# A change to a kernel

A Trainium2 kernel in Tile. Each change is traced through the code before it is run; then its result is given, and at the end why.

## The kernel

This version passes the check below.

~~~python
from contextlib import ExitStack
import concourse.bass as bass
import concourse.tile as tile
from concourse import mybir
from concourse.bass import ds
from concourse.masks import make_identity
from concourse._compat import with_exitstack
F32 = mybir.dt.float32
I32 = mybir.dt.int32
U32 = mybir.dt.uint32
AF = mybir.ActivationFunctionType
ALU = mybir.AluOpType
AX = mybir.AxisListType
PSUM = bass.MemoryType.PSUM
DRAM = bass.MemoryType.DRAM
DVE = mybir.EngineType.DVE
P = 128
LN_EPS = 1e-5
NORM_EPS = 1e-12
GRP = 4
def n_chunks(items, bins):
    return (items + bins * (P - 1)) // P
@with_exitstack
def gps_kernel(ctx: ExitStack, tc: tile.TileContext, x, src, dst, ew, wqkvT, bqkv, wprojT, bproj,
               temp, gate_w, gate_b, wpack, b2, gamma, beta, out):
    nc = tc.nc
    N, C = x.shape
    H = temp.shape[1]
    D = C // H
    NE = gate_w.shape[1]
    ROW = wpack.shape[1]
    KC = C // P
    FF = next(f for f in range(P, 8192, P) if KC * f + (f // P) * C + f // P == ROW)
    NF = FF // P
    EP, EC = src.shape
    NT = (N + P - 1) // P
    CHE = n_chunks(EP * EC, NT)
    CHM = n_chunks(2 * N, NE)
    SCALE = float(D) ** 0.25
    ND = D // 2 + 1
    NQ = ND * D
    FW = NQ + D + 1
    NB = (FW + P - 1) // P
    HH = H // 2
    V1 = D + 1
    HPB = 512 // (NB * V1)
    assert C == KC * P and NQ == (NB - 1) * P + D and FW <= NB * P
    def rows_of(t):
        return min(P, N - t * P)
    groups = [list(range(g, min(g + GRP, NT))) for g in range(0, NT, GRP)]
    def rows_dma(eng, dram, sb, g, store):
        full = [t for t in g if rows_of(t) == P]
        if full:
            d = dram[full[0] * P:(full[-1] + 1) * P, :].rearrange("(t p) c -> p t c", p=P)
            s = sb[:, :len(full), :]
            eng.dma_start(d, s) if store else eng.dma_start(s, d)
        for t in g:
            r = rows_of(t)
            if r < P:
                d, s = dram[t * P:t * P + r, :], sb[:r, t - g[0], :]
                eng.dma_start(d, s) if store else eng.dma_start(s, d)
    const = ctx.enter_context(tc.tile_pool(name="const", bufs=1))
    dram = ctx.enter_context(tc.tile_pool(name="dram", bufs=1, space=DRAM))
    big = ctx.enter_context(tc.tile_pool(name="big", bufs=1))
    xn_d = dram.tile([N, C], F32, name="xn_d")
    es_d = dram.tile([P * CHE, 4], I32, name="es_d")
    xs_d = dram.tile([P * CHM, C], F32, name="xs_d")
    ys_d = dram.tile([P * CHM, C], F32, name="ys_d")
    ident = const.tile([P, P], F32, name="ident")
    make_identity(nc, ident)
    ones = const.tile([P, P], F32, name="ones")
    nc.vector.memset(ones, 1.0)
    before = const.tile([P, P], F32, name="before")
    nc.gpsimd.affine_select(out=before, in_=ones, pattern=[[1, P]], base=0, channel_multiplier=-1,
                            compare_op=ALU.is_gt, fill=0.0)
    iota = const.tile([P, P], F32, name="iota")
    nc.gpsimd.iota(iota, pattern=[[1, P]], base=0, channel_multiplier=0,
                   allow_small_or_imprecise_dtypes=True)
    pidx = const.tile([P, 1], F32, name="pidx")
    nc.gpsimd.iota(pidx, pattern=[[0, 1]], base=0, channel_multiplier=1,
                   allow_small_or_imprecise_dtypes=True)
    zeros = const.tile([P, 512], F32, name="zeros")
    nc.vector.memset(zeros, 0.0)
    def sort_slots(pool, ps_pool, binf, np_, m, nb, nch, slot):
        jidx = pool.tile([P, nch], F32, name="jidx")
        nc.gpsimd.iota(jidx, pattern=[[1, nch]], base=0, channel_multiplier=0,
                       allow_small_or_imprecise_dtypes=True)
        none = pool.tile([P, m], F32, name="none")
        nc.vector.memset(none, 0.0)
        cnt = pool.tile([P, nb], F32, name="cnt")
        for b in range(nb):
            hot = pool.tile([P, m], I32, name="hot", bufs=2)
            nc.vector.tensor_scalar(hot[:np_], binf, float(b), None, op0=ALU.is_equal)
            nc.vector.tensor_reduce(cnt[:np_, b:b + 1], hot[:np_], AX.X, ALU.add)
        tot = ps_pool.tile([P, nb], F32, name="sort_ps")
        nc.tensor.matmul(tot, ones[:np_, :], cnt[:np_, :], start=True, stop=True)
        nci = pool.tile([P, nb], I32, name="nci")
        nc.vector.tensor_scalar(nci, tot, float(P - 1), None, op0=ALU.add)
        nc.vector.tensor_scalar(nci, nci, 7, None, op0=ALU.logical_shift_right)
        nchunk = pool.tile([P, nb], F32, name="nchunk")
        nc.vector.tensor_copy(nchunk, nci)
        cend = pool.tile([P, nb], F32, name="cend")
        nc.vector.tensor_tensor_scan(cend, nchunk, zeros[:, :nb], 0.0, op0=ALU.add, op1=ALU.add)
        base = pool.tile([P, nb], F32, name="base")
        nc.vector.tensor_sub(base, cend, nchunk)
        pre = ps_pool.tile([P, nb], F32, name="sort_ps")
        nc.tensor.matmul(pre[:np_], before[:np_, :np_], cnt[:np_, :], start=True, stop=True)
        nc.vector.scalar_tensor_tensor(base[:np_], base[:np_], float(P), pre[:np_], op0=ALU.mult,
                                       op1=ALU.add)
        nc.vector.tensor_scalar(base[:np_], base[:np_], -1.0, None, op0=ALU.add)
        nc.vector.memset(slot, 0.0)
        for b in range(nb):
            hot = pool.tile([P, m], I32, name="hot", bufs=2)
            nc.vector.tensor_scalar(hot[:np_], binf, float(b), None, op0=ALU.is_equal)
            seen = pool.tile([P, m], F32, name="seen", bufs=2)
            nc.vector.tensor_tensor_scan(seen[:np_], hot[:np_], none[:np_],
                                         base[:np_, b:b + 1], op0=ALU.add, op1=ALU.add)
            nc.vector.copy_predicated(slot, hot[:np_], seen[:np_])
        col = ps_pool.tile([P, 1], F32, name="sort_ps")
        nc.tensor.matmul(col[:nb], cend[0:1, :], ones[0:1, 0:1], start=True, stop=True)
        cendc = pool.tile([P, 1], F32, name="cendc")
        nc.vector.tensor_copy(cendc[:nb], col[:nb])
        past = pool.tile([P, nch], F32, name="past")
        nc.vector.tensor_scalar(past[:nb], jidx[:nb], cendc[:nb], None, op0=ALU.is_ge)
        for j in range(0, nch, 512):
            w = min(512, nch - j)
            ps = ps_pool.tile([P, 512], F32, name="sort_ps")
            nc.tensor.matmul(ps[:, :w], ones[:nb, :], past[:nb, j:j + w], start=True, stop=True)
            yield j, w, ps
    nodes = ctx.enter_context(ExitStack())
    edge = nodes.enter_context(tc.tile_pool(name="edge", bufs=1))
    boff = edge.tile([1, CHE], I32, name="boff")
    erow = edge.tile([P, EC], I32, name="erow")
    zed = edge.tile([P, CHE * 4], I32, name="sorted", tag="sorted")
    nc.gpsimd.memset(zed, 0)
    nc.sync.dma_start(es_d.rearrange("(p j) k -> p (j k)", p=P), zed)
    load = edge.tile([P, EC, 4], I32, name="load", tag="sorted")
    with tc.tile_pool(name="sort", bufs=1) as sp, tc.tile_pool(name="sort_p", bufs=2, space=PSUM) as spp:
        srci = sp.tile([P, EC], I32, name="srci")
        dsti = sp.tile([P, EC], I32, name="dsti")
        ewf = sp.tile([P, EC], F32, name="ewf")
        nc.sync.dma_start(srci[:EP], src)
        nc.sync.dma_start(dsti[:EP], dst)
        nc.sync.dma_start(ewf[:EP], ew)
        bini = sp.tile([P, EC], I32, name="bini")
        nc.vector.tensor_scalar(bini[:EP], srci[:EP], 7, None, op0=ALU.logical_shift_right)
        binf = sp.tile([P, EC], F32, name="binf")
        nc.vector.tensor_copy(binf[:EP], bini[:EP])
        nc.vector.tensor_scalar(bini[:EP], srci[:EP], P - 1, None, op0=ALU.bitwise_and)
        nc.vector.tensor_copy(load[:EP, :, 0], dsti[:EP])
        nc.vector.tensor_copy(load[:EP, :, 1].bitcast(F32), bini[:EP])
        nc.vector.tensor_copy(load[:EP, :, 2].bitcast(F32), ewf[:EP])
        nc.vector.memset(load[:EP, :, 3], 0)
        slot = sp.tile([P, EC], F32, name="slot")
        for j, w, ps in sort_slots(sp, spp, binf[:EP], EP, EC, NT, CHE, slot[:EP]):
            nc.vector.tensor_scalar(boff[:, j:j + w], ps[0:1, :w], float(NT - 1), float(C),
                                    op0=ALU.min, op1=ALU.mult)
        sloti = sp.tile([P, EC], I32, name="sloti")
        nc.vector.tensor_copy(sloti[:EP], slot[:EP])
        lane = sp.tile([P, EC], I32, name="lane")
        nc.vector.tensor_scalar(lane[:EP], sloti[:EP], P - 1, None, op0=ALU.bitwise_and)
        nc.vector.tensor_scalar(sloti[:EP], sloti[:EP], 7, None, op0=ALU.logical_shift_right)
        nc.vector.scalar_tensor_tensor(erow[:EP], lane[:EP], float(CHE), sloti[:EP], op0=ALU.mult,
                                       op1=ALU.add)
    scattered = []
    for c in range(EC):
        i = nc.gpsimd.indirect_dma_start(
            out=es_d, out_offset=bass.IndirectOffsetOnAxis(ap=erow[:EP, c:c + 1], axis=0),
            in_=load[:EP, c, :], in_offset=None)
        tc.declare_no_dep(i.ins, group="edges", reason="each edge has a slot of its own")
        tc.add_to_no_dep_group("edges", i.ins)
        scattered.append(i)
    wq = const.tile([P, KC, 3 * C], F32, name="wq")
    nc.sync.dma_start(wq, wqkvT.rearrange("(k p) f -> p k f", p=P))
    wp = const.tile([P, KC, C], F32, name="wp")
    nc.sync.dma_start(wp, wprojT.rearrange("(k p) f -> p k f", p=P))
    gw = const.tile([P, KC, NE], F32, name="gw")
    nc.sync.dma_start(gw, gate_w.rearrange("(k p) f -> p k f", p=P))
    b2s = const.tile([NE, C], F32, name="b2s")
    nc.sync.dma_start(b2s, b2)
    def row_bcast(v, n, name):
        t = const.tile([P, n], F32, name=name)
        nc.sync.dma_start(t, bass.AP(tensor=v.tensor, offset=v.offset, ap=[[0, P], [1, n]]))
        return t
    bq = row_bcast(bqkv, 3 * C, "bq")
    bp = row_bcast(bproj, C, "bp")
    gb = row_bcast(gate_b, NE, "gb")
    gam = row_bcast(gamma, C, "gam")
    bet = row_bcast(beta, C, "bet")
    fac = const.tile([P, 2, H], F32, name="fac")
    nc.sync.dma_start(fac[:, 0], bass.AP(tensor=temp.tensor, offset=temp.offset, ap=[[0, P], [1, H]]))
    nc.vector.tensor_scalar(fac[:, 0], fac[:, 0], SCALE * SCALE, None, op0=ALU.mult)
    nc.vector.memset(fac[:, 1], SCALE)
    coef = const.tile([P, NB], F32, name="coef")
    nc.vector.memset(coef, 1.0 / N)
    nc.vector.memset(coef[0:D, 0:1], 0.5 / N)
    nc.vector.memset(coef[0:D, NB - 1:NB], 0.5 / N)
    nc.vector.memset(coef[D:2 * D, NB - 1:NB], SCALE ** 2 / N)
    nc.vector.memset(coef[2 * D:2 * D + 1, NB - 1:NB], SCALE ** 4 / N)
    hold = big.tile([P, NT, C], F32, name="hold")
    acc = big.tile([P, NT, C], F32, name="acc")
    wmix = const.tile([P, H, NB, V1], F32, name="wmix")
    def inv_std(pool, var, w):
        s = pool.tile([P, GRP], F32, name="std", bufs=2)
        nc.vector.tensor_scalar(s[:, :w], var, LN_EPS, None, op0=ALU.add)
        nc.scalar.activation(s[:, :w], s[:, :w], AF.Sqrt)
        nc.vector.reciprocal(s[:, :w], s[:, :w])
        return s
    def stats(mv, i, src_ap, r, pool):
        st = pool.tile([P, 6], F32, name="bst", bufs=3)
        nc.vector.bn_stats(st[:r], src_ap)
        nc.vector.bn_aggr(mv[:r, i, :], st[:r])
    def transposed(pool, ps_pool, src_ap, r, name, ps_name):
        ps = ps_pool.tile([P, KC, P], F32, name=ps_name)
        for k in range(KC):
            nc.tensor.transpose(ps[:, k, :r], src_ap[:, k * P:(k + 1) * P], ident[:r, :r])
        t = pool.tile([P, KC, P], F32, name=name, bufs=2)
        nc.scalar.copy(t[:, :, :r], ps[:, :, :r])
        return t
    def features(pool, ext, h0, r):
        f = pool.tile([P, HH, FW], F32, name="feat", bufs=2)
        e = ext[:r, h0:h0 + HH, :]
        nc.vector.tensor_tensor(
            bass.AP(tensor=f.tensor, offset=f.offset,
                    ap=[[f.ap[0][0], r], [FW, HH], [D, ND], [1, D]]),
            bass.AP(tensor=e.tensor, offset=e.offset,
                    ap=[e.ap[0], [e.ap[1][0], HH], [0, ND], [1, D]]),
            bass.AP(tensor=e.tensor, offset=e.offset,
                    ap=[e.ap[0], [e.ap[1][0], HH], [1, ND], [1, D]]),
            op=ALU.mult)
        nc.scalar.copy(f[:r, :, NQ:NQ + D], e[:, :, 0:D])
        nc.scalar.copy(f[:r, :, NQ + D:FW], ones[:r, :HH].rearrange("p (h o) -> p h o", o=1))
        return f
    work = nodes.enter_context(tc.tile_pool(name="work", bufs=2))
    with tc.tile_pool(name="pa_g", bufs=1, space=PSUM) as pg, \
            tc.tile_pool(name="pa", bufs=1, space=PSUM) as pa:
        gram = pg.tile([P, (H + HPB - 1) // HPB, 512], F32, name="gram")
        for b in range(gram.shape[1]):
            nc.tensor.matmul(gram[:, b, :], ones, zeros[:, :512], start=True, stop=False,
                             skip_group_check=True)
        for g in groups:
            xg = work.tile([P, GRP, C], F32, name="xg", bufs=3)
            rows_dma(nc.sync, x, xg, g, False)
            mv = work.tile([P, GRP, 2], F32, name="mv", bufs=2)
            if rows_of(g[-1]) < P:
                nc.vector.memset(mv, 1.0)
            for i, t in enumerate(g):
                stats(mv, i, xg[:rows_of(t), i, :], rows_of(t), work)
            rstd = inv_std(work, mv[:, :len(g), 1], len(g))
            for i, t in enumerate(g):
                r = rows_of(t)
                nc.vector.tensor_scalar(xg[:r, i, :], xg[:r, i, :], mv[:r, i, 0:1],
                                        rstd[:r, i:i + 1], op0=ALU.subtract, op1=ALU.mult)
            rows_dma(nc.sync, xn_d, xg, g, True)
            for i, t in enumerate(g):
                r = rows_of(t)
                xT = transposed(work, pa, xg[:r, i, :], r, "xT", "tp")
                qkv = pa.tile([P, 2, 512], F32, name="qkv", bufs=2)
                for k in range(KC):
                    nc.tensor.matmul(qkv[:r, 0, :2 * C], xT[:, k, :r], wq[:, k, :2 * C],
                                     start=k == 0, stop=k == KC - 1)
                for k in range(KC):
                    nc.tensor.matmul(qkv[:r, 1, :C], xT[:, k, :r], wq[:, k, 2 * C:],
                                     start=k == 0, stop=k == KC - 1)
                qk = work.tile([P, 2 * H, D], F32, name="qk")
                nc.vector.tensor_add(qk[:r].rearrange("p h d -> p (h d)"), qkv[:r, 0, :2 * C],
                                     bq[:r, :2 * C])
                v1 = work.tile([P, H, V1], F32, name="v1")
                nc.scalar.copy(v1[:r, :, 0:1], ones[:r, :H].rearrange("p (h o) -> p h o", o=1))
                nc.vector.tensor_add(v1[:r, :, 1:V1],
                                     qkv[:r, 1, :C].rearrange("p (h d) -> p h d", d=D),
                                     bq[:r, 2 * C:].rearrange("p (h d) -> p h d", d=D))
                sq = work.tile([P, 2 * H, D], F32, name="sq")
                nc.scalar.activation(sq[:r], qk[:r], AF.Square)
                nrm = work.tile([P, 2 * H], F32, name="nrm")
                nc.vector.tensor_reduce(nrm[:r], sq[:r], AX.X, ALU.add)
                nc.scalar.activation(nrm[:r], nrm[:r], AF.Sqrt)
                nc.vector.tensor_scalar(nrm[:r, :H], nrm[:r, :H], SCALE, None, op0=ALU.mult)
                nc.vector.tensor_scalar(nrm[:r], nrm[:r], NORM_EPS, None, op0=ALU.max)
                nc.vector.reciprocal(nrm[:r], nrm[:r])
                nc.vector.tensor_mul(nrm[:r], nrm[:r], fac[:r].rearrange("p a h -> p (a h)"))
                nc.vector.tensor_mul(hold[:r, t, :].rearrange("p (h d) -> p h d", d=D), qk[:r, :H, :],
                                     nrm[:r, :H, None].to_broadcast([r, H, D]))
                ext = work.tile([P, H, D + D // 2], F32, name="ext")
                nc.vector.tensor_mul(ext[:r, :, :D], qk[:r, H:, :],
                                     nrm[:r, H:, None].to_broadcast([r, H, D]))
                nc.scalar.copy(ext[:r, :, D:], ext[:r, :, :D // 2])
                for h0 in range(0, H, HH):
                    f = features(work, ext, h0, r)
                    for h in range(h0, h0 + HH):
                        for b in range(NB):
                            w = min(P, FW - b * P)
                            o = ((h % HPB) * NB + b) * V1
                            nc.tensor.matmul(gram[:w, h // HPB, o:o + V1],
                                             f[:r, h - h0, b * P:b * P + w], v1[:r, h, :],
                                             start=False, stop=t == NT - 1, skip_group_check=True)
        for bank in range(gram.shape[1]):
            n = min(HPB, H - bank * HPB)
            gv = gram[:, bank, :n * NB * V1].rearrange("p (h b e) -> p h b e", b=NB, e=V1)
            for b in range(NB):
                w = min(P, FW - b * P)
                nc.vector.tensor_scalar(wmix[:w, bank * HPB:bank * HPB + n, b, :], gv[:w, :, b, :],
                                        coef[:w, b:b + 1], None, op0=ALU.mult)
    with tc.tile_pool(name="pb", bufs=2, space=PSUM) as pb, \
            tc.tile_pool(name="gnn", bufs=3) as gp, tc.tile_pool(name="pgnn", bufs=2, space=PSUM) as pgn:
        def mix(t, xg, i):
            r = rows_of(t)
            ext = work.tile([P, H, D + D // 2], F32, name="ext")
            q = hold[:r, t, :].rearrange("p (h d) -> p h d", d=D)
            nc.scalar.copy(ext[:r, :, :D], q)
            nc.scalar.copy(ext[:r, :, D:], q[:, :, :D // 2])
            y = pb.tile([P, H, V1], F32, name="y", bufs=1)
            for h0 in range(0, H, HH):
                f = features(work, ext, h0, r)
                for h in range(h0, h0 + HH):
                    tp = pb.tile([P, NB - 1, P], F32, name="tp")
                    for b in range(NB - 1):
                        nc.tensor.transpose(tp[:, b, :r], f[:r, h - h0, b * P:(b + 1) * P],
                                            ident[:r, :r])
                    w = FW - (NB - 1) * P
                    tl = pb.tile([P, P], F32, name="tl")
                    nc.tensor.transpose(tl[:w, :r], f[:r, h - h0, (NB - 1) * P:], ident[:r, :r])
                    fT = work.tile([P, NB, P], F32, name="fT", bufs=3)
                    nc.scalar.copy(fT[:, :NB - 1, :r], tp[:, :, :r])
                    nc.scalar.copy(fT[:w, NB - 1, :r], tl[:w, :r])
                    for b in range(NB):
                        k = min(P, FW - b * P)
                        nc.tensor.matmul(y[:r, h, :], fT[:k, b, :r], wmix[:k, h, b, :],
                                         start=b == 0, stop=b == NB - 1)
            rec = work.tile([P, H, 1], F32, name="rec")
            nc.vector.reciprocal(rec[:r], y[:r, :, 0:1])
            o = work.tile([P, H, D], F32, name="o")
            nc.vector.tensor_mul(o[:r], y[:r, :, 1:V1], rec[:r].to_broadcast([r, H, D]))
            oT = transposed(work, pb, o[:r].rearrange("p h d -> p (h d)"), r, "xT", "tl")
            pj = pb.tile([P, C], F32, name="pj", bufs=1)
            for k in range(KC):
                nc.tensor.matmul(pj[:r], oT[:, k, :r], wp[:, k, :], start=k == 0, stop=k == KC - 1)
            nc.vector.tensor_add(xg[:r, i, :], xg[:r, i, :], bp[:r])
            nc.vector.tensor_add(hold[:r, t, :], pj[:r], xg[:r, i, :])
        sed = edge.tile([P, CHE, 4], I32, name="sed", tag="sorted")
        nc.sync.dma_start(sed, es_d.rearrange("(p j) k -> p j k", p=P))
        nc.vector.memset(acc, 0.0)
        accf = acc.rearrange("p t c -> p (t c)")
        for g in groups:
            xg = work.tile([P, GRP, C], F32, name="xg", bufs=3)
            rows_dma(nc.sync, x, xg, g, False)
            for i, t in enumerate(g):
                mix(t, xg, i)
        for j in range(CHE):
            m = gp.tile([P, C], F32, name="msg", bufs=8)
            nc.gpsimd.indirect_dma_start(
                out=m, out_offset=None, in_=xn_d,
                in_offset=bass.IndirectOffsetOnAxis(ap=sed[:, j, 0:1], axis=0))
            s = gp.tile([P, P], F32, name="sel", bufs=4)
            nc.vector.tensor_scalar(s, iota, sed[:, j, 1:2].bitcast(F32), sed[:, j, 2:3].bitcast(F32),
                                    op0=ALU.is_equal, op1=ALU.mult)
            ps = pgn.tile([P, C], F32, name="agg")
            nc.tensor.matmul(ps, s, m, start=True, stop=True)
            off = nc.values_load(boff[0:1, j:j + 1], engines=[DVE], min_val=0, max_val=(NT - 1) * C,
                                 skip_runtime_bounds_check_because="it is clamped to the last block")
            nc.vector.tensor_tensor(accf[:, ds(off, C)], accf[:, ds(off, C)], ps, op=ALU.add)
    nodes.close()
    work = ctx.enter_context(tc.tile_pool(name="work2", bufs=2))
    route = ctx.enter_context(tc.tile_pool(name="route", bufs=1))
    bins = route.tile([P, NT, 2], F32, name="bins")
    nc.vector.memset(bins, -1.0)
    top = route.tile([P, NT, 2], F32, name="top")
    nc.vector.memset(top, 0.0)
    slots = route.tile([P, NT, 2], I32, name="slots")
    widx = route.tile([P, CHM], I32, name="widx")
    gates = route.tile([P, NT, NE], F32, name="gates")
    zx = route.tile([P, 8, C], F32, name="zx")
    nc.vector.memset(zx, 0.0)
    for j in range(0, CHM, 8):
        w = min(8, CHM - j)
        nc.sync.dma_start(xs_d[j * P:(j + w) * P, :].rearrange("(j p) c -> p j c", p=P), zx[:, :w, :])
    with tc.tile_pool(name="pc", bufs=2, space=PSUM) as pc:
        for g in groups:
            mv = work.tile([P, GRP, 2], F32, name="mv", bufs=2)
            if rows_of(g[-1]) < P:
                nc.vector.memset(mv, 1.0)
            for i, t in enumerate(g):
                r = rows_of(t)
                nc.vector.tensor_add(hold[:r, t, :], hold[:r, t, :], acc[:r, t, :])
                stats(mv, i, hold[:r, t, :], r, work)
            rstd = inv_std(work, mv[:, :len(g), 1], len(g))
            for i, t in enumerate(g):
                r = rows_of(t)
                nc.vector.tensor_scalar(acc[:r, t, :], hold[:r, t, :], mv[:r, i, 0:1],
                                        rstd[:r, i:i + 1], op0=ALU.subtract, op1=ALU.mult)
                xT = transposed(work, pc, acc[:r, t, :], r, "xT", "tp")
                lg = pc.tile([P, NE], F32, name="lg")
                for k in range(KC):
                    nc.tensor.matmul(lg[:r], xT[:, k, :r], gw[:, k, :], start=k == 0,
                                     stop=k == KC - 1)
                ls = work.tile([P, NE], F32, name="ls")
                nc.vector.tensor_add(ls[:r], lg[:r], gb[:r])
                m8 = work.tile([P, 8], F32, name="m8")
                i8 = work.tile([P, 8], U32, name="i8")
                nc.vector.max(m8[:r], ls[:r])
                nc.vector.max_index(i8[:r], m8[:r], ls[:r])
                nc.vector.tensor_copy(top[:r, t, :], m8[:r, 0:2])
                nc.vector.tensor_copy(bins[:r, t, :], i8[:r, 0:2])
    nc.vector.tensor_sub(top[:, :, 1], top[:, :, 1], top[:, :, 0])
    nc.scalar.activation(top[:, :, 1], top[:, :, 1], AF.Exp)
    nc.vector.tensor_scalar(top[:, :, 0], top[:, :, 1], 1.0, None, op0=ALU.add)
    nc.vector.reciprocal(top[:, :, 0], top[:, :, 0])
    nc.vector.tensor_mul(top[:, :, 1], top[:, :, 1], top[:, :, 0])
    with tc.tile_pool(name="msort", bufs=1) as sp, tc.tile_pool(name="msort_p", bufs=2, space=PSUM) as spp:
        slot = sp.tile([P, 2 * NT], F32, name="slot")
        for j, w, ps in sort_slots(sp, spp, bins.rearrange("p t k -> p (t k)"), P, 2 * NT, NE, CHM, slot):
            ef = sp.tile([P, 512], F32, name="ef", bufs=2)
            nc.vector.tensor_scalar(ef[:, :w], ps[:, :w], float(NE - 1), float(P), op0=ALU.min,
                                    op1=ALU.mult)
            nc.vector.tensor_scalar(widx[:, j:j + w], ef[:, :w], pidx, None, op0=ALU.add)
        nc.vector.tensor_copy(slots.rearrange("p t k -> p (t k)"), slot)
        g1 = sp.tile([P, NT, NE], F32, name="g1")
        experts = iota[:, None, :NE].to_broadcast([P, NT, NE])
        for k, gt in ((0, gates), (1, g1)):
            nc.vector.tensor_tensor(gt, experts, bins[:, :, k:k + 1].to_broadcast([P, NT, NE]),
                                    op=ALU.is_equal)
            nc.vector.tensor_mul(gt, gt, top[:, :, k:k + 1].to_broadcast([P, NT, NE]))
        nc.vector.tensor_add(gates, gates, g1)
    for t in range(NT):
        r = rows_of(t)
        for k in range(2):
            i = nc.gpsimd.indirect_dma_start(
                out=xs_d, out_offset=bass.IndirectOffsetOnAxis(ap=slots[:r, t, k:k + 1], axis=0),
                in_=acc[:r, t, :], in_offset=None)
            tc.declare_no_dep(i.ins, group="tokens", reason="each token has slots of its own")
            tc.add_to_no_dep_group("tokens", i.ins)
    with tc.tile_pool(name="moe", bufs=3) as mp, tc.tile_pool(name="pm", bufs=2, space=PSUM) as pm:
        W2 = KC * FF
        B1 = W2 + NF * C
        for j in range(CHM):
            wt = mp.tile([P, ROW], F32, name="wt")
            nc.gpsimd.indirect_dma_start(
                out=wt, out_offset=None, in_=wpack,
                in_offset=bass.IndirectOffsetOnAxis(ap=widx[:, j:j + 1], axis=0))
            xc = mp.tile([P, C], F32, name="xc")
            nc.sync.dma_start(xc, xs_d[j * P:(j + 1) * P, :])
            xT = transposed(mp, pm, xc, P, "xcT", "tp")
            ph = pm.tile([P, NF, P], F32, name="ph")
            hT = mp.tile([P, NF, P], F32, name="hT", bufs=2)
            for f in range(NF):
                for k in range(KC):
                    nc.tensor.matmul(ph[:, f, :], wt[:, k * FF + f * P:k * FF + (f + 1) * P],
                                     xT[:, k, :], start=k == 0, stop=k == KC - 1)
                nc.scalar.activation(hT[:, f, :], ph[:, f, :], AF.Relu, bias=wt[:, B1 + f:B1 + f + 1])
            py = pm.tile([P, C], F32, name="py")
            for f in range(NF):
                nc.tensor.matmul(py, hT[:, f, :], wt[:, W2 + f * C:W2 + (f + 1) * C], start=f == 0,
                                 stop=f == NF - 1)
            yc = mp.tile([P, C], F32, name="yc")
            nc.vector.tensor_copy(yc, py)
            nc.sync.dma_start(ys_d[j * P:(j + 1) * P, :], yc)
    with tc.tile_pool(name="fin", bufs=2) as fp, tc.tile_pool(name="pe", bufs=2, space=PSUM) as pe:
        for g in groups:
            z = fp.tile([P, GRP, C], F32, name="z", bufs=3)
            mv = work.tile([P, GRP, 2], F32, name="mv", bufs=2)
            if rows_of(g[-1]) < P:
                nc.vector.memset(mv, 1.0)
            for i, t in enumerate(g):
                r = rows_of(t)
                gps = pe.tile([NE, P], F32, name="gps")
                nc.tensor.transpose(gps[:, :r], gates[:r, t, :], ident[:r, :r])
                gT = fp.tile([NE, P], F32, name="gT")
                nc.scalar.copy(gT[:, :r], gps[:, :r])
                pb2 = pe.tile([P, C], F32, name="pb2")
                nc.tensor.matmul(pb2[:r], gT[:, :r], b2s, start=True, stop=True)
                nc.vector.tensor_add(z[:r, i, :], pb2[:r], acc[:r, t, :])
                for k in range(2):
                    ye = fp.tile([P, C], F32, name="ye", bufs=6)
                    nc.gpsimd.indirect_dma_start(
                        out=ye[:r], out_offset=None, in_=ys_d,
                        in_offset=bass.IndirectOffsetOnAxis(ap=slots[:r, t, k:k + 1], axis=0))
                    nc.vector.scalar_tensor_tensor(z[:r, i, :], ye[:r], top[:r, t, k:k + 1],
                                                   z[:r, i, :], op0=ALU.mult, op1=ALU.add)
                stats(mv, i, z[:r, i, :], r, fp)
            rstd = inv_std(fp, mv[:, :len(g), 1], len(g))
            for i, t in enumerate(g):
                r = rows_of(t)
                nc.vector.tensor_scalar(z[:r, i, :], z[:r, i, :], mv[:r, i, 0:1], rstd[:r, i:i + 1],
                                        op0=ALU.subtract, op1=ALU.mult)
                nc.vector.tensor_mul(z[:r, i, :], z[:r, i, :], gam[:r])
                nc.vector.tensor_add(z[:r, i, :], z[:r, i, :], bet[:r])
                nc.vector.tensor_add(z[:r, i, :], z[:r, i, :], hold[:r, t, :])
            rows_dma(nc.sync, out, z, g, True)
def _edge_shape(n):
    p = next(p for p in range(P, 0, -1) if n % p == 0)
    return p, n // p
def kernel(x, src, dst, edge_weight, L0_mix_Wqkv, L0_mix_bqkv, L0_mix_Wproj, L0_mix_bproj,
           L0_mix_temperature, L0_ffn_gate_w, L0_ffn_gate_b, L0_ffn_w1, L0_ffn_b1, L0_ffn_w2,
           L0_ffn_b2, L0_ffn_gamma, L0_ffn_beta):
    import numpy as np
    import concourse.bacc as bacc
    from concourse.bass_utils import run_bass_kernel_spmd
    a = {k: np.asarray(v) for k, v in dict(
        x=x, src=src, dst=dst, ew=edge_weight, wqkv=L0_mix_Wqkv, bqkv=L0_mix_bqkv,
        wproj=L0_mix_Wproj, bproj=L0_mix_bproj, temp=L0_mix_temperature, gate_w=L0_ffn_gate_w,
        gate_b=L0_ffn_gate_b, w1=L0_ffn_w1, b1=L0_ffn_b1, w2=L0_ffn_w2, b2=L0_ffn_b2,
        gamma=L0_ffn_gamma, beta=L0_ffn_beta).items()}
    e, c, f = a["w1"].shape
    es = _edge_shape(a["src"].size)
    wpack = np.concatenate([
        a["w1"].reshape(e, c // P, P, f).transpose(0, 2, 1, 3).reshape(e * P, -1),
        a["w2"].reshape(e, f // P, P, c).transpose(0, 2, 1, 3).reshape(e * P, -1),
        a["b1"].reshape(e, f // P, P).transpose(0, 2, 1).reshape(e * P, -1)], axis=1)
    ins = [
        ("x", a["x"]), ("src", a["src"].reshape(es)), ("dst", a["dst"].reshape(es)),
        ("ew", a["ew"].reshape(es)), ("wqkvT", a["wqkv"].T), ("bqkv", a["bqkv"][None]),
        ("wprojT", a["wproj"].T), ("bproj", a["bproj"][None]), ("temp", a["temp"].reshape(1, -1)),
        ("gate_w", a["gate_w"]), ("gate_b", a["gate_b"][None]), ("wpack", wpack), ("b2", a["b2"]),
        ("gamma", a["gamma"][None]), ("beta", a["beta"][None])]
    nc = bacc.Bacc("TRN2", target_bir_lowering=False, num_devices=1)
    arrays, args = {}, []
    for name, v in ins:
        v = np.ascontiguousarray(v)
        arrays[f"in_{name}"] = v
        args.append(nc.dram_tensor(f"in_{name}", v.shape, mybir.dt.from_np(v.dtype),
                                   kind="ExternalInput").ap())
    args.append(nc.dram_tensor("out_0", a["x"].shape, F32, kind="ExternalOutput").ap())
    with tile.TileContext(nc) as tc:
        gps_kernel(tc, *args)
    r = run_bass_kernel_spmd(nc, [arrays], core_ids=[0])
    return r.results[0]["out_0"]
~~~

## The check

Each version is built for the chip and then run in the instruction-level simulator with its race detector on. The run must end, and the outputs must be finite and agree with the reference within bounds. A version can fail by a data race, a semaphore race, a deadlock, NaN or inf, wrong values, a read of memory that it has not written, or a refusal by the build. The simulator fills memory that was never written with NaN and refuses most reads of bytes that still belong to an earlier tile. Tile gives a tile its slot at its first write; tiles of one tag take their slots in the order in which the code first writes them, while other ready work may be reordered; a deadlock over slots is found when the kernel is built.

## Change 1, to the kernel above

~~~diff
--- before.py
+++ after.py
@@ -44,6 +44,9 @@
     HH = H // 2
     V1 = D + 1
     HPB = 512 // (NB * V1)
+    MAIN = (NB - 1) * P
+    TAIL = FW - MAIN
+    assert MAIN == 512 and H // 2 * TAIL <= 512 and TAIL > 64
     assert C == KC * P and NQ == (NB - 1) * P + D and FW <= NB * P
     def rows_of(t):
         return min(P, N - t * P)
@@ -218,7 +221,7 @@
         nc.scalar.copy(t[:, :, :r], ps[:, :, :r])
         return t
     def features(pool, ext, h0, r):
-        f = pool.tile([P, HH, FW], F32, name="feat", bufs=2)
+        f = pool.tile([P, HH, FW], F32, name="feat", tag="feat", bufs=2)
         e = ext[:r, h0:h0 + HH, :]
         nc.vector.tensor_tensor(
             bass.AP(tensor=f.tensor, offset=f.offset,
@@ -234,8 +237,8 @@
     work = nodes.enter_context(tc.tile_pool(name="work", bufs=2))
     with tc.tile_pool(name="pa_g", bufs=1, space=PSUM) as pg, \
             tc.tile_pool(name="pa", bufs=1, space=PSUM) as pa:
-        gram = pg.tile([P, (H + HPB - 1) // HPB, 512], F32, name="gram")
-        for b in range(gram.shape[1]):
+        gram = pg.tile([P, H // 2 + 1, 512], F32, name="gram")
+        for b in range(H // 2 + 1):
             nc.tensor.matmul(gram[:, b, :], ones, zeros[:, :512], start=True, stop=False,
                              skip_group_check=True)
         for g in groups:
@@ -255,7 +258,7 @@
             for i, t in enumerate(g):
                 r = rows_of(t)
                 xT = transposed(work, pa, xg[:r, i, :], r, "xT", "tp")
-                qkv = pa.tile([P, 2, 512], F32, name="qkv", bufs=2)
+                qkv = pa.tile([P, 2, 512], F32, name="qkv")
                 for k in range(KC):
                     nc.tensor.matmul(qkv[:r, 0, :2 * C], xT[:, k, :r], wq[:, k, :2 * C],
                                      start=k == 0, stop=k == KC - 1)
@@ -288,18 +291,26 @@
                 for h0 in range(0, H, HH):
                     f = features(work, ext, h0, r)
                     for h in range(h0, h0 + HH):
-                        for b in range(NB):
-                            w = min(P, FW - b * P)
-                            o = ((h % HPB) * NB + b) * V1
-                            nc.tensor.matmul(gram[:w, h // HPB, o:o + V1],
-                                             f[:r, h - h0, b * P:b * P + w], v1[:r, h, :],
-                                             start=False, stop=t == NT - 1, skip_group_check=True)
-        for bank in range(gram.shape[1]):
-            n = min(HPB, H - bank * HPB)
-            gv = gram[:, bank, :n * NB * V1].rearrange("p (h b e) -> p h b e", b=NB, e=V1)
+                        p0, q = 64 * (h % 2), h // 2
+                        for ps, c0, c1 in ((gram[p0:p0 + V1, q, :MAIN], 0, MAIN),
+                                           (gram[p0:p0 + V1, H // 2, q * TAIL:(q + 1) * TAIL], MAIN, FW)):
+                            nc.tensor.matmul(ps, v1[:r, h, :], f[:r, h - h0, c0:c1], start=False,
+                                             stop=t == NT - 1, skip_group_check=True)
+        gsum = work.tile([P, H // 2 * FW], F32, name="gsum", tag="feat")
+        nc.scalar.copy(gsum, gram.rearrange("p b c -> p (b c)")[:, :H // 2 * FW])
+    with tc.tile_pool(name="pw", bufs=2, space=PSUM) as pw:
+        for h0 in range(0, H, HPB):
+            n = min(HPB, H - h0)
+            wps = pw.tile([P, HPB, NB, V1], F32, name="wps")
+            for h in range(h0, h0 + n):
+                p0, q = 64 * (h % 2), h // 2
+                for b in range(NB):
+                    c0, w = (q * MAIN + b * P, P) if b < NB - 1 else (H // 2 * MAIN + q * TAIL, TAIL)
+                    nc.tensor.transpose(wps[:w, h - h0, b, :], gsum[p0:p0 + V1, c0:c0 + w],
+                                        ident[p0:p0 + V1, p0:p0 + V1])
             for b in range(NB):
                 w = min(P, FW - b * P)
-                nc.vector.tensor_scalar(wmix[:w, bank * HPB:bank * HPB + n, b, :], gv[:w, :, b, :],
+                nc.vector.tensor_scalar(wmix[:w, h0:h0 + n, b, :], wps[:w, :n, b, :],
                                         coef[:w, b:b + 1], None, op0=ALU.mult)
     with tc.tile_pool(name="pb", bufs=2, space=PSUM) as pb, \
             tc.tile_pool(name="gnn", bufs=3) as gp, tc.tile_pool(name="pgnn", bufs=2, space=PSUM) as pgn:
@@ -341,12 +352,7 @@
         nc.sync.dma_start(sed, es_d.rearrange("(p j) k -> p j k", p=P))
         nc.vector.memset(acc, 0.0)
         accf = acc.rearrange("p t c -> p (t c)")
-        for g in groups:
-            xg = work.tile([P, GRP, C], F32, name="xg", bufs=3)
-            rows_dma(nc.sync, x, xg, g, False)
-            for i, t in enumerate(g):
-                mix(t, xg, i)
-        for j in range(CHE):
+        def gather(j):
             m = gp.tile([P, C], F32, name="msg", bufs=8)
             nc.gpsimd.indirect_dma_start(
                 out=m, out_offset=None, in_=xn_d,
@@ -359,6 +365,16 @@
             off = nc.values_load(boff[0:1, j:j + 1], engines=[DVE], min_val=0, max_val=(NT - 1) * C,
                                  skip_runtime_bounds_check_because="it is clamped to the last block")
             nc.vector.tensor_tensor(accf[:, ds(off, C)], accf[:, ds(off, C)], ps, op=ALU.add)
+        done = 0
+        for g in groups:
+            xg = work.tile([P, GRP, C], F32, name="xg", bufs=3)
+            rows_dma(nc.sync, x, xg, g, False)
+            for i, t in enumerate(g):
+                mix(t, xg, i)
+                upto = CHE * (t + 1) // NT
+                for j in range(done, upto):
+                    gather(j)
+                done = upto
     nodes.close()
     work = ctx.enter_context(tc.tile_pool(name="work2", bufs=2))
     route = ctx.enter_context(tc.tile_pool(name="route", bufs=1))
~~~

### Trace

1. The diff, hunk by hunk.
- Hunk 1: adds `MAIN`, `TAIL` and an assert on them.
- Hunk 2: gives `f` the explicit tag "feat", bufs=2 as before.
- Hunk 3: `gram` becomes `H // 2 + 1` PSUM banks, each opened by a zero matmul.
- Hunk 4: `qkv` drops `bufs=2` and takes the single slot of pool `pa`.
- Hunk 5: the gram matmuls swap operands and write at partition `p0` 0 or 64; new SBUF tile `gsum` in tag "feat"; new PSUM pool `pw` with `wps`; PE transposes feed `wmix`.
- Hunk 6: the edge loop becomes `gather(j)`.
- Hunk 7: `gather` calls are interleaved after each `mix`; touches `sed`, `boff`, `acc`, tags msg, sel, agg.

2. Sizes. The assert `NQ == (NB - 1) * P + D` with `MAIN == 512` needs (D//2+1)·D = 512 + D, so D = 32. Then ND = 17, NQ = 544, FW = 577, NB = 5, V1 = 33, TAIL = 65, HPB = 512 // 165 = 3. D = 16 would also satisfy the old assert (144 = 128 + 16), but then `coef[D:2 * D]` would start at partition 16, and the new assert names 512, so D = 32 is taken. H is not printed. `qkv[:r, 0, :2 * C]` caps C at 256, so H is 8 or 4. The trace uses C = 256, H = 8, HH = 4. The assert holds: 4·65 = 260 ≤ 512, 65 > 64.

3. Does PSUM fit in the first phase? `gram` is 5 banks. `tp` is [P, 2, 128] fp32, 1 KiB, padded to 1 bank. `qkv` is 2 banks with one slot. The total is 5 + 1 + 2 = 8 of 8; the old total was 3 + 1 + 4 = 8. `pw` opens after `pg` and `pa` close and takes 2 slots of 3·5·33·4 = 1980 bytes, each inside one 2048-byte bank.

4. Can one `qkv` slot deadlock? Its readers are the two `tensor_add` calls into `qk` and `v1`. They wait on this trip's qkv matmuls and on slots of `qk` and `v1` held by trip t−2, whose readers come earlier in the code. No reader waits on the next `qkv`, so the slot is always released.

5. Accumulation bits. `matmul(gram[:, b, :], ones, zeros[:, :512], start=True)` writes 128 partitions × 512 columns in each of banks 0..4. By the Trainium skill, page "PSUM — Partial Sum Buffer", this clears and then sets the bits of every column written, and a later matmul without the first flag adds where the bit is set. All later gram matmuls carry `start=False`, so no group clears another group's bits.

6. Gram targets by hand.
- h = 0: p0 = 0, q = 0; main to partitions 0..32, bank 0, columns 0..511; tail to bank 4, columns 0..64.
- h = 3: p0 = 64, q = 1; partitions 64..96, bank 1; tail columns 65..129.
- h = 7: p0 = 64, q = 3; bank 3; tail columns 195..259.

Each output lies in one bank, with N = 512 or 65, and starts at partition 0 or 64. Both operands start at partition 0 with r rows, so all writes come from one row tile. Heads 2q and 2q+1 share columns but use quadrants 0–1 and 2–3. The product is `v1.T @ f`, shape [33, columns], the transpose of the old block.

7. Does `gsum` read unwritten PSUM? The copy covers flat columns 0..2307, that is banks 0..3 and columns 0..259 of bank 4, on all 128 partitions. Step 5 wrote zeros on all of it, including partitions 33..63 and 97..127. The read is fp32 on ScalarE, contiguous over banks, 2308 elements, under ScalarE's 4K limit for PSUM. Tile orders it after the writes of `gram`.

8. The tag of `gsum`. Size: 4·577·4 = 9232 bytes, equal to `feat` [P, 4, 577], so the slot does not grow. Do the slot counts agree? `feat` asks for bufs=2, and `gsum` takes the default of `work`, opened with `bufs=2`; `features` is always called with `work`. `gsum` needs a slot at the copy. The last two `f` tiles are released after the last gram matmuls, which the copy waits for anyway. The first `f` in `mix` takes the other slot. The second waits for `gsum` or the first `f`; the readers of `gsum` are the `pw` transposes, which need nothing from `mix`. That breaks any cycle.

9. Transposes into `wps`. For h = 3, b = 2: c0 = 512 + 256 = 768, which is bank 1 column 256, feature rows 256..383. For h = 7, b = 4: c0 = 2048 + 195 = 2243, w = 65, ending at 2308. The input `gsum[p0:p0+33, ...]` and `ident[p0:p0+33, p0:p0+33]` start at the same partition, and that diagonal block is an identity. The output is [w, 33] at partition 0. The last `tensor_scalar` reads `wps[:w, :n, b, :]` with w = 65 for b = 4 and n = 3, 3, 2, exactly the written part. `wmix[:w, h, b, :]` has its old meaning.

10. Do two row tiles write one bank at once? For h0 = 0 the transposes go h = 0 (operand rows 0..32), h = 1 (rows 64..96), h = 2 (rows 0..32). The Trainium skill, page "TensorE: Matmul & The Clock Gate", states that the row position of a tile follows the start partition of the operands, and that matmuls in distinct row groups run concurrently. It gives order of start and end, not exclusion. So the last transpose of h = 0, into `wps[:65, 0, 4, :]`, and the first of h = 1, into `wps[:128, 1, 0, :]`, come from different row tiles. Both write the single bank of `wps`, on shared quadrants 0..2. The Trainium skill, page "PSUM — Partial Sum Buffer", states that different row tiles may not access one bank at the same time, that software must synchronise them, and that such writes raise a collision. Is there a wait between the two? They write disjoint columns, neither reads what the other writes, and Tile gives two TensorE instructions on one bank queue order only. No printed line adds a semaphore. The same pair recurs at h = 1→2, 3→4, 4→5 and 6→7. This is an unordered PSUM bank conflict on every schedule.

11. The interleaved gather. `upto = CHE * (t + 1) // NT` rises with t and equals CHE at t = NT−1, so each j in 0..CHE−1 runs once, in order. `memset(acc, 0.0)` and the load of `sed` precede the first call. `xn_d` is fully written in the first phase. `mix` touches `hold`, not `acc`. PSUM is unchanged: y 1, tp 2, tl 2, pj 1, agg 2, in all 8 banks. Each msg, sel and agg tile is read within its own call, so its slot is released before later trips need it.

12. Weighing. Space, initialisation, indices and slots close at steps 3 to 9 and 11. The one fault is step 10: back-to-back transposes from row positions 0 and 64 into the one-bank tile `wps`, first met at h = 0→1 after the first phase. Whether the builder itself checks this pair is not printed. The forecast is a PSUM bank conflict reported as a data race.

Verdict before the run: it fails with a data race (chance of passing: 27 in 100).

### Result

The version failed with a data race.

~~~text
PsumBankConflict: PSUM bank conflict (core 0): PE WRITE(wps_5848) and the earlier PE WRITE(wps_5848) both use PSUM bank 0, partitions 0-31, and nothing orders them: the earlier instruction is PE instruction #1100 and engine PE is only synchronized with PE instructions through #1093. PSUM collision: two Tensor Engine matmuls from different row tiles (stationary operands at SBUF partitions 0 and 64, tiling mode 64x128) write the same PSUM bank quadrant (partitions 0-64 and 0-127) without ordering. The PE array runs different row tiles of one tiling mode concurrently; on trn2 this is NRT error 1004 (PSUM_COLLISION) at 4 or more fp32 columns per matmul and silently wrong sums at 1-2 columns.
Prior Instruction I-5853 :  PE Matmult out=[dt.float32@wps_5848_set+132:[[495, 65], [1, 33]]] in=[dt.float32@ident_67_set:[[128, 33], [1, 33]], dt.float32@gsum_5841_set+2048:[[2308, 33], [1, 65]]] start_tensor_calc=True stop_tensor_calc=True is_transpose=True tile_size=(64, 128) tile_position=(0, 0) 
Current Instruction I-5854 :  PE Matmult out=[dt.float32@wps_5848_set+165:[[495, 128], [1, 33]]] in=[dt.float32@ident_67_set+8256:[[128, 33], [1, 33]], dt.float32@gsum_5841_set+147712:[[2308, 33], [1, 128]]] start_tensor_calc=True stop_tensor_calc=True is_transpose=True tile_size=(64, 128) tile_position=(64, 0) 
~~~

## Trying a fix

Step 10 found this fault: I-5853 at `wps` offset 132 is h = 0, b = 4, and I-5854 at offset 165 is h = 1, b = 0, with row tiles 0 and 64. A repair must give each parity of head its own `wps` tiles.

~~~diff
--- before.py
+++ after.py
@@ -300,16 +300,17 @@
         nc.scalar.copy(gsum, gram.rearrange("p b c -> p (b c)")[:, :H // 2 * FW])
     with tc.tile_pool(name="pw", bufs=2, space=PSUM) as pw:
-        for h0 in range(0, H, HPB):
-            n = min(HPB, H - h0)
+        wpair = wmix.rearrange("p (q s) b e -> p q s b e", s=2)
+        for s, q0 in [(s, q0) for s in range(2) for q0 in range(0, H // 2, HPB)]:
+            n = min(HPB, H // 2 - q0)
+            p0 = 64 * s
             wps = pw.tile([P, HPB, NB, V1], F32, name="wps")
-            for h in range(h0, h0 + n):
-                p0, q = 64 * (h % 2), h // 2
+            for q in range(q0, q0 + n):
                 for b in range(NB):
                     c0, w = (q * MAIN + b * P, P) if b < NB - 1 else (H // 2 * MAIN + q * TAIL, TAIL)
-                    nc.tensor.transpose(wps[:w, h - h0, b, :], gsum[p0:p0 + V1, c0:c0 + w],
+                    nc.tensor.transpose(wps[:w, q - q0, b, :], gsum[p0:p0 + V1, c0:c0 + w],
                                         ident[p0:p0 + V1, p0:p0 + V1])
             for b in range(NB):
                 w = min(P, FW - b * P)
-                nc.vector.tensor_scalar(wmix[:w, h0:h0 + n, b, :], wps[:w, :n, b, :],
+                nc.vector.tensor_scalar(wpair[:w, q0:q0 + n, s, b, :], wps[:w, :n, b, :],
                                         coef[:w, b:b + 1], None, op0=ALU.mult)
     with tc.tile_pool(name="pb", bufs=2, space=PSUM) as pb, \
~~~

Each `wps` tile now receives one row position. With H = 8 the tiles hold 3, 1, 3 and 1 heads; the third reuses the first's slot only after its VectorE readers, which waited for the transposes. PSUM stays two banks. `wpair` maps q, s to head 2q + s, so `wmix` keeps its meaning. The risks are the five-dimensional view and a fault in the later interleaved phase that the race hid; both look small. Chance of passing: 86 in 100.

The patched version passed the check.

The patched version passed, so no race or second fault showed; it was not run on a chip. The patch cures the fault: no `wps` tile mixes row positions, and a reused slot waits for its readers. It keeps the change, at the price of four tiles instead of three and 20 `tensor_scalar` calls instead of 15. The sentence "A repair must give each parity of head its own `wps` tiles" is too strong: a wait between row tiles would also do.

## Why change 1 failed

The rule that decides the case is the one step 10 takes from the PSUM page, and the message agrees: different row tiles of one tiling mode may not write one bank × quadrant at once, and software must order them. Before the change, the transposes took `ident[:r, :r]` at partition 0, one row tile, so queue order sufficed. A chip would be harmed: at 33 columns, page and message give error 1004.

The trace in hindsight. Step 10 decided it and named the exact pair reported. Step 2 assumed H = 8, C = 256 without printed shapes; the row pitch 2308 = 4·577 of `gsum` confirms H = 8, and with D = 32 that gives C = 256. The doubt in step 12 is settled: the build accepted the kernel and the simulator's detector reported the pair. The message shows one of the pairs listed in step 10 and says nothing of the further ones. The trace named no second fault, and the run of the patched version showed none.

To carry over. When a change makes TensorE operands start at different SBUF partitions, such as 0 and 64, check whether matmuls or transposes from those row tiles write the same PSUM bank and quadrant with no wait between them, whether or not they are consecutive. Disjoint columns and queue order do not separate them when they run in one tiling mode, so such writes must be kept apart, for example by giving each row tile its own PSUM tile, or by a wait or an explicit drain between them.
